# A change to a kernel

A Trainium2 kernel in Tile for eight cores. Each change is traced through the code before it is run; then its result is given, and at the end why.

## The inputs

From the reference program:

~~~python
kernel_name = 'mk_hybrid_d1_jaxref_r8_4b864a'
~~~

The reference program's inputs, by name, type and shape, before any split over the cores:

~~~text
L0_attn_a_hidden_states: bfloat16 [32, 256, 128]
L0_attn_a_Wq: bfloat16 [128, 128]
L0_attn_a_bq: bfloat16 [128]
L0_attn_a_Wk: bfloat16 [128, 128]
L0_attn_a_bk: bfloat16 [128]
L0_attn_a_Wv: bfloat16 [128, 128]
L0_attn_a_bv: bfloat16 [128]
L0_attn_a_rel_bias: bfloat16 [32, 16]
L0_attn_b_qkv_proj: bfloat16 [384, 128]
L0_attn_b_qkv_bias: bfloat16 [384]
L0_attn_b_out_proj: bfloat16 [128, 128]
L0_attn_b_out_bias: bfloat16 [128]
L0_ffn_sg: bfloat16 [352, 128]
L0_ffn_su: bfloat16 [352, 128]
L0_ffn_sd: bfloat16 [128, 352]
L0_ffn_rg: bfloat16 [7, 352, 128]
L0_ffn_ru: bfloat16 [7, 352, 128]
L0_ffn_rd: bfloat16 [7, 128, 352]
L0_ffn_wr: bfloat16 [7, 128]
L0_ffn_rb: bfloat16 [7]
~~~

## The kernel

This version passes the check below. Parts that the changes do not touch are left out, as marked.

~~~python
import numpy as np
import ml_dtypes
import concourse.bass as bass
import concourse.tile as tile
from concourse import mybir
from contextlib import ExitStack
BF = mybir.dt.bfloat16
F16 = mybir.dt.float16
F32 = mybir.dt.float32
ACT = mybir.ActivationFunctionType
ALU = mybir.AluOpType
AX = mybir.AxisListType
PSUM = bass.MemoryType.PSUM
SCALE = 8.0 ** -0.5
GROUPS = [list(range(8))]
# ... lines 16 to 28 left out
def _const_table():
# ... lines 30 to 33 left out
    def add(name, arr):
        nonlocal pos
        full = np.zeros((128, arr.shape[1]), np.float32)
        full[:arr.shape[0]] = arr
        cols[name] = (pos, pos + arr.shape[1])
        pos += arr.shape[1]
        parts.append(full)
# ... lines 41 to 55 left out
def kernel(tc, ins, outs):
    nc = tc.nc
    out = outs[0]
    I = {k.replace("L0_", ""): v for k, v in ins.items()}
    with ExitStack() as es:
        cp = es.enter_context(tc.tile_pool(name="const", bufs=1))
        wp = es.enter_context(tc.tile_pool(name="work", bufs=2))
        sp = es.enter_context(tc.tile_pool(name="small", bufs=4))
        tiles = {}
        def T(name, shape, dt):
            if name not in tiles:
                tiles[name] = cp.tile(shape, dt, name=name)
            return tiles[name]
        xin = I["attn_a_hidden_states"]
        x_bf = T("x_bf", [128, 2, 2, 2, 128], BF)
        cst, col = _const_table()
        cdram = nc.inline_tensor(cst.astype(np.float16), name="ctab")
        idram = nc.inline_tensor(np.eye(128).astype(ml_dtypes.bfloat16), name="itab")
        ctab = T("ctab_sb", [128, cst.shape[1]], F16)
        identb = T("identb", [128, 128], BF)
        relb = T("relb", [128, 16], BF)
        nc.gpsimd.memset(relb[:], 0.0)
        wqkv = T("wqkv", [128, 3, 128], BF)
        bqk = T("bqk", [128, 2], BF)
        bv_bc = T("bv_bc", [128, 128], BF)
        rb_bc = T("rb_bc", [128, 7], BF)
# ... lines 82 to 98 left out
        nc.gpsimd.dma_start(out=rb_bc[:], in_=I["ffn_rb"].rearrange("(o h) -> o h", o=1).broadcast_to([128, 7]))
        nc.gpsimd.dma_start(out=bo_bc[:], in_=I["attn_b_out_bias"].rearrange("(o h) -> o h", o=1).broadcast_to([128, 128]))
        def C(name, rows=128):
            a, b = col[name]
            return ctab[0:rows, a:b]
        ident, flip, onehot, onesB, hones = C("ident"), C("flip"), C("onehot", 32), C("onesB"), C("hones")
# ... lines 105 to 122 stand in the diff
        uT = T("uT", [128, 8, 352], BF)
        wbT = T("wbT", [128, 384], BF)
        woT = T("woT", [128, 128], BF)
        dnat = T("dnat", [128, 22, 128], BF)
        dT = T("dT", [128, 22, 128], BF)
        def load_weights(after):
            L = []
            tr = lambda o, i: L.append(nc.sync.dma_start_transpose(out=o, in_=i))
            ld = lambda o, i: L.append(nc.sync.dma_start(out=o, in_=i))
            R = I["ffn_rd"]
            S = I["ffn_sd"]
            ld(wr_n[:], I["ffn_wr"][:, :])
            tr(gT[:, 0:1, :], I["ffn_sg"][:, :])
            tr(gT[:, 1:8, :].rearrange("h e i -> h (e i)").unsqueeze(1), I["ffn_rg"].rearrange("e i h -> (e i) h"))
            tr(uT[:, 0:1, :], I["ffn_su"][:, :])
            tr(uT[:, 1:8, :].rearrange("h e i -> h (e i)").unsqueeze(1), I["ffn_ru"].rearrange("e i h -> (e i) h"))
            ld(dnat[:, 0:2, :].rearrange("p a b -> p (a b)"), S[:, 0:256])
            ld(dnat[:, 2:16, :].rearrange("p (e c) i -> p e (c i)", c=2), R[:, :, 0:256].rearrange("e h i -> h e i"))
            ld(dnat[:, 16:20, 64:128], R[0:7:2, :, 256:320].rearrange("e h i -> h e i"))
            ld(dnat[:, 17:20, 0:64], R[1:7:2, :, 256:320].rearrange("e h i -> h e i"))
            ld(dnat[:, 16, 0:64], S[:, 256:320])
            for k in range(1, 4):
                ld(dnat[:, 20:22, 32 * k:32 * k + 32], R[k - 1:7:4, :, 320:352].rearrange("e h i -> h e i"))
            ld(dnat[:, 20, 0:32], S[:, 320:352])
            ld(dnat[:, 21, 0:32], R[3, :, 320:352])
            tr(wbT[:].unsqueeze(1), I["attn_b_qkv_proj"][:, :])
            tr(woT[:].unsqueeze(1), I["attn_b_out_proj"][:, :])
            ld(bbn[:], I["attn_b_qkv_bias"].rearrange("(i c) -> i c", c=3))
            for x in L:
                if after is not None:
                    order(x, after)
        def order(later, earlier):
            tc.add_manual_dep(later.ins, earlier.ins.name, mybir.DependencyInfo(mybir.DependencyClass.NoSync, mybir.DependencyReason.DATA),
                              reason="queue order")
        bbn = T("bbn", [128, 3], BF)
# ... lines 158 to 176 stand in the diff
            st = sp.tile([128, n, 6], F32, name="ln_st", tag=f"ln_st{n}")
            mv = sp.tile([128, n, 2], F32, name="ln_mv", tag=f"ln_mv{n}")
            rs = sp.tile([128, n], F32, name="ln_rs", tag=f"ln_rs{n}")
            ve = sp.tile([128, n], F32, name="ln_ve", tag=f"ln_ve{n}")
            for i in range(n):
                nc.vector.bn_stats(out=st[:, i, :], in_=src(tiles[i]))
            for i in range(n):
                nc.vector.bn_aggr(out=mv[:, i, :], in_=st[:, i, :])
            nc.vector.tensor_scalar_add(out=ve[:], in0=mv[:, :, 1], scalar1=1e-5)
            pw = nc.gpsimd.tensor_tensor(out=rs[:], in0=ve[:], in1=negh[:, 0:n], op=ALU.pow)
            yield pw
            yield None
            for i in range(n):
                (eng or nc.vector).tensor_scalar(out=dst[:, tiles[i], :], in0=src(tiles[i]), scalar1=mv[:, i, 0:1], scalar2=rs[:, i:i + 1],
                                                 op0=ALU.subtract, op1=ALU.mult)
            yield None
        def ffn_prep(which, hf, t0, nt, xsrc, ready, pm, nd, by_dma=False):
            N = nt * 128
            xnt = wp.tile([128, nt, 128], F16, name="xnt", tag=f"xnt{nt}")
            src = lambda i: xsrc[:, hf * 4 + t0 + i, :]
            for pr in range(nt // 2):
                while not ready(t0 // 2 + pr):
# ... lines 199 to 204 stand in the diff
            yield
            xT = wp.tile([128, N], F16, name="xT", tag=f"xT{nt}")
            nc.vector.tensor_copy(out=xT[:], in_=pt[:].rearrange("p a b -> p (a b)"))
# ... lines 208 to 216 stand in the diff
            nc.vector.tensor_tensor(out=lg[:, :, 0:7], in0=pl[:], in1=rb_f[:].unsqueeze(1).broadcast_to([128, nt, 7]), op=ALU.add)
            mx = sp.tile([128, nt, 8], F32, name="mx", tag=f"mx{nt}")
            for t in range(nt):
                nc.vector.max(out=mx[:, t, :], in_=lg[:, t, :])
            df = sp.tile([128, nt], F32, name="df", tag=f"df{nt}")
            nc.vector.tensor_tensor(out=df[:], in0=mx[:, :, 0], in1=mx[:, :, 1], op=ALU.subtract)
            th = sp.tile([128, nt], F32, name="th", tag=f"th{nt}")
            nc.scalar.activation(out=th[:], in_=df[:], func=ACT.Tanh, scale=0.5)
            k1 = sp.tile([128, nt, 8], F32, name="k1", tag=f"k1{nt}")
            nc.vector.tensor_tensor(out=k1[:], in0=lg[:], in1=mx[:, :, 0:1].broadcast_to([128, nt, 8]), op=ALU.is_ge)
# ... lines 227 to 232 stand in the diff
            nc.vector.tensor_tensor(out=k2[:], in0=k2[:], in1=w2[:].unsqueeze(2).broadcast_to([128, nt, 8]), op=ALU.mult)
# ... lines 234 to 239 stand in the diff
                    nc.tensor.transpose(pw[:, t, :], wc[:, t, :], ident)
                yield
                wT = wp.tile([8, N], F16, name="wT8", tag="wT8")
                nc.vector.tensor_copy(out=wT[:], in_=pw[:].rearrange("p a b -> p (a b)"))
                wd = nc.dram_tensor(f"wd{which}{hf}{int(len(drams))}", [8, N], F16)
                drams.append(wd)
# ... lines 246 to 250 left out
                for i in range(7):
                    nc.gpsimd.tensor_tensor(out=xw[:, i + 1, :], in0=xT[:], in1=wb[:, i, :], op=ALU.mult)
                st[which, hf, t0][2][0] = 7
                return
            wt = wtp[which][hf][:, t0:t0 + nt]
            nc.vector.tensor_tensor(out=wt.rearrange("p t (r k) -> p t k r", r=4)[:, :, 0:2, :],
# ... lines 257 to 262 stand in the diff
            yield
            wT = wp.tile([128, N], F16, name="wT", tag=f"wT{nt}")
            nc.vector.tensor_copy(out=wT[:], in_=pw[:].rearrange("p a b -> p (a b)"))
            pbs = {}
            def bcast(i):
                r, k = i % 4, i // 4
# ... lines 269 to 275 stand in the diff
                    bcast(i + 1)
                if i < nd:
                    nc.vector.tensor_tensor(out=xw[:, i + 1, :], in0=xT[:], in1=pbs[i][:], op=ALU.mult)
                else:
                    wb = wp.tile([128, N], F16, name="wb", tag=f"wb{nt}")
                    nc.scalar.copy(out=wb[:], in_=pbs[i][:])
                    nc.gpsimd.tensor_tensor(out=xw[:, i + 1, :], in0=xT[:], in1=wb[:], op=ALU.mult)
                st[which, hf, t0][2][0] = i + 1
                yield
        CHUNKS = [0, 1, 2, 3, 4, 5, 16, 6, 7, 17, 8, 9, 20, 10, 11, 18, 12, 13, 14, 15, 19, 21]
        def up(dst, w, ci, xs):
            if ci < 16:
                nc.tensor.matmul(dst, lhsT=w[:, ci // 2, ci % 2 * 128:ci % 2 * 128 + 128], rhs=xs(ci // 2))
                return
            n, e0, i0 = (2, 2 * (ci - 16), 256) if ci < 20 else (4, 4 * (ci - 20), 320)
# ... lines 291 to 297 stand in the diff
            acc = ps.tile([128, nt, 128], F32, name="acc", tag="acc")
            pend = []
            top = lambda ci: ci // 2 if ci < 16 else 2 * (ci - 16) + 1 if ci < 20 else 4 * (ci - 20) + 3
            def down(ci, hh):
                for t in range(nt):
                    nc.tensor.matmul(acc[:, t, :], lhsT=hh[:, t * 128:(t + 1) * 128], rhs=dT[:, ci, :],
                                     start=(ci == CHUNKS[0] and t == 0), stop=True, skip_group_check=True)
            for ci in CHUNKS:
                bg(0)
                while have[0] < top(ci):
                    bg(2)
                x = ps.tile([128, 2, 512], F32, name="gu", tag="x")
# ... lines 310 to 320 stand in the diff
                else:
                    nc.vector.tensor_tensor(out=hh[:], in0=sg[:], in1=u, op=ALU.mult)
# ... lines 323 to 328 stand in the diff
            nc.vector.tensor_tensor(out=dst, in0=acc[:], in1=xsrc[:, hf * 4 + t0:hf * 4 + t0 + nt, :], op=ALU.add)
        xn = T("xn", [128, 2, 2, 2, 128], F16)
        xres = T("xres", [128, 2, 4, 128], F32)
# ... lines 332 to 401 stand in the diff
                o = 0
                for s in srcs:
                    n = s.shape[0]
                    nc.tensor.transpose(pw[:, o:o + n], s, identb[0:n, 0:n])
                    o += n
# ... lines 407 to 414 stand in the diff
                for i, (bp, r, j) in enumerate(grp):
                    h = 4 * r + j
                    if bp not in pvt:
                        pvt[bp] = [psM.tile([128, 2, 16, 9], F32, name="pvo", tag="acc"), 0]
                    o, cnt = pvt[bp]
                    for bb in range(2):
                        for kc in range(2):
                            c0 = bb * 256 + (1 - kc) * 128
                            v = Vx[:, bp, bb, h, :] if hf == 1 and kc == 0 and not safe else Vt[:, bp, kc, bb, h, :]
                            nc.tensor.matmul(o[:, bb, h, :], lhsT=pt_[:, i, c0:c0 + 128], rhs=v,
                                             start=(cnt == 0 and bb == 0 and kc == 0), stop=True, skip_group_check=True)
                    pvt[bp][1] += 1
                    if pvt[bp][1] == 16:
                        rc = sp.tile([128, 2, 16], F32, name="rc", tag="rc")
                        nc.vector.reciprocal(out=rc[:], in_=o[:, :, :, 8])
                        at = wp.tile([128, 2, 16, 8], F32, name="at", tag="at")
                        nc.vector.tensor_tensor(out=at[:], in0=o[:, :, :, 0:8],
                                                in1=rc[:].unsqueeze(3).broadcast_to([128, 2, 16, 8]), op=ALU.mult)
                        nc.vector.tensor_tensor(out=x1[:, hf * 4 + 2 * bp:hf * 4 + 2 * bp + 2, :], in0=at[:].rearrange("p a h d -> p a (h d)"),
                                                in1=xres[:, hf, 2 * bp:2 * bp + 2, :], op=ALU.add)
                        x1_ready.add((hf, bp))
            prev = None
            for grp in groups:
                n = len(grp)
                pT = wp.tile([128, 2, 512], BF, name="pT", tag="pT", bufs=3)
                if not safe:
                    sc = psM.tile([128, 2, 512], F32, name="sc", tag="x")
# ... lines 442 to 477 stand in the diff
                            nc.tensor.matmul(sq[:, hf, :], lhsT=toep[:, r, j, :], rhs=flip, start=False, stop=True, skip_group_check=True)
                            nm = sp.tile([128, 1], F32, name="nm", tag="nm")
                            nc.vector.tensor_reduce(out=nm[:], in_=sq[:], axis=AX.XY, op=ALU.max)
                            nc.vector.tensor_scalar_mul(out=nm[:], in0=nm[:], scalar1=-1.0)
                            pq_ = wp.tile([128, 2, 128], BF, name="pq_", tag="pq_")
                            nc.scalar.activation(out=pq_[:], in_=sq[:], func=ACT.Exp, bias=nm[:])
                            pp = psM.tile([128, 2, 128], BF, name="pp", tag="m")
                            for kc in range(2):
# ... lines 486 to 493 stand in the diff
                inc = cc.remote_dma_broadcast_einops(x2r[hf][:], x2s[hf][:], remote_sem=recv, rearrange="R (S p) t f -> S (R p) t f")
                cc.wait_inc(recv, inc, acquire=[x2r[hf][:]])
        def attn_b(hf, safe, psM, extra):
            mt = lambda shape, dt, name: psM.tile(shape, dt, name=name, tag="m")
# ... lines 498 to 503 stand in the diff
            yield
# ... lines 505 to 510 stand in the diff
            Xm = wp.tile([128, 4, 32, 16], F16, name="Xm", tag="Xm")
            pk = mt([128, 512], F32, "pkb")
            nc.tensor.matmul(pk[:], lhsT=wbT[:, 1:384:3], rhs=xbT[:])
            pq = mt([128, 512], F32, "pqb")
            nc.tensor.matmul(pq[:], lhsT=wbT[:, 0:384:3], rhs=xbT[:])
            yield
            nc.scalar.activation(out=f2(Kb[:]), in_=pk[:], func=ACT.Identity, bias=bbf[:, 1:2])
# ... lines 518 to 524 stand in the diff
                                     start=(i == 0), stop=True, skip_group_check=True)
            for j in range(4):
                nc.vector.tensor_scalar_mul(out=Xm[:, j], in0=(QTb if safe else Kb)[:], scalar1=maskJ[:, j:j + 1])
                if j == 1:
# ... lines 529 to 533 left out
            def scores(rr):
# ... lines 535 to 541 left out
                for n in range(16):
                    for r in rr:
                        rs = slice(32 * r, 32 * r + 32)
                        nc.tensor.matmul(sr[r][:, :, n], lhsT=XmV[rs, :, n], rhs=(Kb if safe else QTb)[rs, :, n],
                                         tile_position=(32 * r, 0), start=(n == 0), stop=True, skip_group_check=True)
            def exps(rr):
                for r in rr:
# ... lines 549 to 552 left out
                    sv = sr[r].rearrange("p m n -> p n m")
                    nc.vector.tensor_reduce(out=mx_[:], in_=sv, axis=AX.X, op=ALU.max)
                    e1 = wp.tile([128, 16, 32], F32, name="e1", tag="e1")
                    nc.vector.tensor_tensor(out=e1[:], in0=sv, in1=mx_[:].unsqueeze(2).broadcast_to([128, 16, 32]), op=ALU.subtract)
                    e2 = wp.tile([128, 16, 32], BF, name="e2", tag="e2")
                    nc.scalar.activation(out=e2[:], in_=e1[:], func=ACT.Exp)
                    e3 = wp.tile([128, 16, 32], BF, name="e3", tag="e3")
# ... lines 560 to 566 stand in the diff
                vb(1)
                yield
                exps([0, 1])
                vb(2)
                vb(3)
                yield
                scores([2, 3])
                yield
                exps([2, 3])
            else:
# ... lines 577 to 592 stand in the diff
                for r in range(4):
                    for nn in range(4):
                        nc.tensor.matmul(po_[t // 2][32 * nn:32 * nn + 32, t % 2, r, :], lhsT=PT[:, r, :, 4 * t + nn], rhs=Vbd[hf][:, 4 * t + nn, r, :],
                                         tile_position=(0, 32 * nn), start=(t % 2 == 0 and r == 0), stop=True, skip_group_check=True)
# ... lines 597 to 608 left out
            pt = mt([128, 4, 128], F16, "ptO")
# ... lines 610 to 616 left out
            px = mt([128, 4, 128], F32, "px")
            for i in range(4):
                nc.tensor.matmul(px[:, i, :], lhsT=outT[:, i * 128:(i + 1) * 128], rhs=woT[:])
            yield
# ... lines 621 to 643 stand in the diff
            nc.tensor.matmul(pbo[:], lhsT=bbn[:, 2:3].broadcast_to([128, 128]), rhs=woT[:])
            yield
            nc.vector.tensor_tensor(out=bot[:], in0=pbo[:], in1=bo_bc[:], op=ALU.add)
            yield
        def forward(safe):
            k = int(safe)
# ... lines 650 to 652 left out
            queue = []
            def bg(n=1):
                for _ in range(n):
                    while queue:
                        try:
                            next(queue[0])
                            break
                        except StopIteration:
                            queue.pop(0)
# ... lines 662 to 720 stand in the diff
~~~

## The check

Each version is built for the chip and then run in the instruction-level simulator with its race detector on. The run must end, and the outputs must be finite and agree with the reference within bounds. A version can fail by a data race, a semaphore race, a deadlock, NaN or inf, wrong values, a read of memory that it has not written, or a refusal by the build. The simulator fills memory that was never written with NaN and refuses most reads of bytes that still belong to an earlier tile. Tile gives a tile its slot at its first write; tiles of one tag take their slots in the order in which the code first writes them, while other ready work may be reordered; a deadlock over slots is found when the kernel is built. The race detector takes semaphore waits and drains, with what follows from them, as order. Queue order serves between TensorE's matmuls and transposes, except in the row-tile case below; on another engine it does not order a compute instruction's write after an earlier compute instruction's read, whatever the distance. It also counts as data races, when nothing orders them, two engines on one PSUM bank and 32-partition quadrant, reads included; two matmuls from different row tiles of one tiling mode into one bank and quadrant; and two Pool instructions in which different Q7 cores both read or both write the same 16 partitions, the cores being counted from each operand's start partition. A wait on an engine's compute instruction covers its earlier compute instructions. Most reads of SBUF or PSUM bytes last written under another tensor's name are refused, padding included.

## Change 1, to the kernel above

~~~diff
--- before.py
+++ after.py
@@ -105,18 +105,13 @@
         oh31, ohc = C("oh31", 32), C("ohc", 32)
         sel = C("sel").rearrange("p (k c) -> p k c", k=2)
         bqkf = T("bqkf", [128, 2], F32)
-        nc.vector.tensor_copy(out=bqkf[:], in_=bqk[:])
         maskJ = T("maskJ", [128, 4], F32)
-        nc.vector.tensor_copy(out=maskJ[:], in_=C("maskJ"))
+        maskH = T("maskH", [128, 16], F32)
         rb_f = T("rb_f", [128, 7], F32)
-        nc.gpsimd.tensor_copy(out=rb_f[:], in_=rb_bc[:])
         negh = T("negh", [128, 8], F32)
         nc.gpsimd.memset(negh[:], -0.5)
         toep = T("toep", [128, 4, 4, 128], F16)
         toc = T("toc", [128, 4, 4, 32], F16)
-        nc.gpsimd.memset(toc[:], 0.0)
-        toz = T("toz", [128, 32], F16)
-        nc.gpsimd.memset(toz[:], 0.0)
         ec = T("ec", [128, 16], F32)
         Vx = T("Vx", [128, 2, 2, 16, 9], F16)
         gT = T("gT", [128, 8, 352], BF)
@@ -158,19 +153,25 @@
         won = T("won", [128, 128], BF)
         wrT = T("wrT", [128, 7], BF)
         Vt = T("Vt", [128, 2, 2, 2, 16, 9], F16)
-        nc.gpsimd.memset(Vt[:, :, :, :, :, 8:9], 1.0)
         drams = []
         wtp = [[T(f"wtp{a}{b}", [128, 4, 128], F16) for b in range(2)] for a in range(2)]
         Vbd = [T(f"Vbd{a}", [128, 16, 4, 36], F16) for a in range(2)]
         bnd = T("bnd", [128, 4, 2, 16], BF)
         def bound(ps, tag, q, k, c):
+            sqs = []
+            for i, src in enumerate((q, k)):
+                sq = wp.tile([128, 512], BF, name="sq", tag="sq", bufs=4)
+                nc.gpsimd.tensor_tensor(out=sq[:], in0=src, in1=src, op=ALU.mult)
+                sqs.append(sq)
+            for _ in range(8):
+                yield
             pn = ps.tile([128, 2, 4, 16], F32, name="pn", tag=tag)
-            for i, src in enumerate((q, k)):
-                sq = wp.tile([128, 512], BF, name="sq", tag="sq")
-                nc.gpsimd.tensor_tensor(out=sq[:], in0=src, in1=src, op=ALU.mult)
+            for i, sq in enumerate(sqs):
                 for t in range(4):
                     nc.tensor.matmul(pn[:, i, t, :], lhsT=sq[:, t * 128:(t + 1) * 128], rhs=hones, start=(i == 0 and t == 0), stop=True,
                                      skip_group_check=True)
+            yield
+            yield
             nc.vector.tensor_reduce(out=bnd[:, c], in_=pn[:].rearrange("p a t h -> p a h t"), axis=AX.X, op=ALU.max)
         def ln_steps(src, tiles, dst, eng=None):
             n = len(tiles)
@@ -199,6 +200,8 @@
                     yield
                 for _ in ln_steps(src, [2 * pr, 2 * pr + 1], xnt):
                     yield
+            yield
+            yield
             pt = pm.tile([128, nt, 128], F16, name="ptf", tag="m")
             for t in range(nt):
                 nc.tensor.transpose(pt[:, t, :], xnt[:, t, :], ident)
@@ -208,9 +211,11 @@
             xw = wp.tile([128, 8, N], F16, name="xw", tag=f"xw{nt}")
             st[which, hf, t0] = (xT, xw, [0])
             yield
+            yield
             pl = pm.tile([128, nt, 7], F32, name="pl", tag="m")
             for t in range(nt):
                 nc.tensor.matmul(pl[:, t, :], lhsT=xT[:, t * 128:(t + 1) * 128], rhs=wrT[:], start=(t == 0), stop=True, skip_group_check=True)
+            yield
             yield
             lg = sp.tile([128, nt, 8], F32, name="lg", tag=f"lg{nt}")
             nc.vector.memset(lg[:, :, 7:8], -1e30)
@@ -227,6 +232,7 @@
             k2 = sp.tile([128, nt, 8], F32, name="k2", tag=f"k2{nt}")
             nc.vector.tensor_tensor(out=k2[:], in0=lg[:], in1=mx[:, :, 1:2].broadcast_to([128, nt, 8]), op=ALU.is_ge)
             yield
+            yield
             w2 = sp.tile([128, nt], F32, name="w2", tag=f"w2{nt}")
             nc.vector.tensor_scalar(out=w2[:], in0=th[:], scalar1=-0.5, scalar2=0.5, op0=ALU.mult, op1=ALU.add)
             nc.vector.tensor_tensor(out=k1[:], in0=k1[:], in1=th[:].unsqueeze(2).broadcast_to([128, nt, 8]), op=ALU.mult)
@@ -234,6 +240,7 @@
             if by_dma:
                 wc = sp.tile([128, nt, 8], F16, name="wc", tag=f"wc{nt}")
                 nc.vector.tensor_tensor(out=wc[:], in0=k1[:], in1=k2[:], op=ALU.add)
+                yield
                 yield
                 pw = pm.tile([8, nt, 128], F16, name="pwT", tag="m")
                 for t in range(nt):
@@ -257,6 +264,7 @@
                                     in0=k1[:].rearrange("p t (k r) -> p t k r", k=2),
                                     in1=k2[:].rearrange("p t (k r) -> p t k r", k=2), op=ALU.add)
             yield
+            yield
             pw = pm.tile([128, nt, 128], F16, name="pwT", tag="m")
             for t in range(nt):
                 nc.tensor.transpose(pw[:, t, :], wt[:, t, :], ident)
@@ -269,7 +277,9 @@
                 pbs[i] = pm.tile([128, N], F32, name="pb", tag="m")
                 nc.tensor.matmul(pbs[i][:], lhsT=sel[32 * r:32 * r + 32, k, :], rhs=wT[32 * r:32 * r + 32, :], tile_position=(32 * r, 0))
             yield
+            yield
             bcast(0)
+            yield
             yield
             for i in range(7):
                 if i < 6:
@@ -291,7 +301,7 @@
             m = 128 // n
             for k in range(n):
                 nc.tensor.matmul(dst[m * k:m * k + m, :], lhsT=w[:, e0 + k, i0:i0 + m], rhs=xs(e0 + k), tile_position=(0, m * k))
-        def ffn_half(which, hf, t0, nt, xsrc, dst, ps, bg):
+        def ffn_half(which, hf, t0, nt, xsrc, dst, ps, bg, carry, off):
             xT, xw, have = st[which, hf, t0]
             N = nt * 128
             xu = lambda e: xT[:] if e == 0 else xw[:, e, :]
@@ -310,11 +320,13 @@
                 g, u = x[:, 0, 0:N], x[:, 1, 0:N]
                 up(g, gT, ci, lambda e: xT[:])
                 up(u, uT, ci, xu)
+                while carry:
+                    carry.pop()()
                 sg = wp.tile([128, N], F16, name="sg", tag=f"sg{nt}", bufs=4)
                 nc.scalar.activation(out=sg[:], in_=g, func=ACT.Silu)
                 bg(1)
                 hh = wp.tile([128, N], F16, name="hh", tag=f"hh{nt}", bufs=6)
-                if CHUNKS.index(ci) % 5 == 3:
+                if off and CHUNKS.index(ci) % 5 == 3:
                     ub = wp.tile([128, N], F16, name="ub", tag=f"ub{nt}")
                     nc.scalar.copy(out=ub[:], in_=u)
                     nc.gpsimd.tensor_tensor(out=hh[:], in0=sg[:], in1=ub[:], op=ALU.mult)
@@ -323,6 +335,7 @@
                 pend.append((ci, hh))
                 if len(pend) > 3:
                     down(*pend.pop(0))
+                bg(3)
             while pend:
                 bg(2)
                 down(*pend.pop(0))
@@ -332,70 +345,114 @@
         x1 = T("x1", [128, 8, 128], F32)
         xnT = T("xnT", [128, 2, 512], F16)
         QT = T("QT", [128, 2, 2, 2, 128], F16)
-        Km = T("Km", [128, 4, 2, 2, 2, 128], F16)
+        Km = T("Km", [128, 16, 2, 2, 2, 128], F16)
         x2s = [T(f"x2s{h}", [128, 4, 128], F32) for h in range(2)]
         x2r = [T(f"x2r{h}", [128, 4, 128], F32) for h in range(2)]
         x3 = T("x3", [128, 8, 128], F32)
-        y = T("y", [128, 2, 4, 128], BF)
+        y = [T(f"y{h}", [128, 4, 128], BF) for h in range(2)]
         bot = T("bot", [128, 128], F32)
         bbf = T("bbf", [128, 3], F32)
-        gath = nc.dram_tensor("gath", [32, 256, 128], BF)
+        gaths = [nc.dram_tensor(f"gath{h}", [32, 128, 128], BF) for h in range(2)]
         f2 = lambda a: a.rearrange("p a b -> p (a b)")
         jobs = [(wrT[:], [wr_n[:]])]
         for c0 in range(0, 22, 8):
             c1 = min(22, c0 + 8)
             jobs.append((dT[:, c0:c1, :].rearrange("p a b -> p (a b)"), [dnat[:, i, :] for i in range(c0, c1)]))
-        with tc.tile_pool(name="ps0", bufs=2, space=PSUM) as ps0:
-            for c in range(4):
-                pf = ps0.tile([128, 32, 16], F32, name="pf", tag="t")
-                for q in range(32):
-                    nc.tensor.matmul(pf[:, q, :], lhsT=onehot[:, c * 32 + q:c * 32 + q + 128], rhs=relb[0:32], start=(q == 0), stop=True,
-                                     skip_group_check=True)
-                nc.scalar.copy(out=toep[:, :, :, c * 32:c * 32 + 32].rearrange("p r j q -> p q (r j)"), in_=pf[:])
-            pf = ps0.tile([32, 32, 16], F32, name="pfc", tag="t")
+        pool = es.enter_context(tc.tile_pool(name="psum", bufs=2, space=PSUM))
+        bufs = {"m": 2, "acc": 2, "x": 2}
+        class Ps:
+            def tile(self, shape, dt, name, tag):
+                return pool.tile(shape, dt, name=name, tag=tag, bufs=bufs[tag])
+        ps = Ps()
+        kbs = [T(f"kb{bp}", [128, 512], F16) for bp in range(2)]
+        def toep_block(c):
+            pf = ps.tile([128, 32, 16], F32, "pf", "m")
+            for q in range(32):
+                nc.tensor.matmul(pf[:, q, :], lhsT=onehot[:, c * 32 + q:c * 32 + q + 128], rhs=relb[0:32], start=(q == 0), stop=True,
+                                 skip_group_check=True)
+            nc.scalar.copy(out=toep[:, :, :, c * 32:c * 32 + 32].rearrange("p r j q -> p q (r j)"), in_=pf[:])
+        def ln_pair(bp):
+            xv = x_bf[:, bp].rearrange("p a b f -> p (a b) f")
+            for _ in zip(*(ln_steps(lambda i: xv[:, i, :], pr, xn[:, bp].rearrange("p a b f -> p (a b) f")) for pr in ([0, 1], [2, 3]))):
+                yield
+        def x_transposed(bp):
+            pt = ps.tile([128, 512], F16, "pt", "acc")
+            for t in range(4):
+                nc.tensor.transpose(pt[:, t * 128:(t + 1) * 128], xn[:, bp, t // 2, t % 2, :], ident)
+            yield
+            nc.vector.tensor_copy(out=xnT[:, bp, :], in_=pt[:])
+        def project(bp, tag):
+            pk = ps.tile([128, 512], F32, "pk", tag)
+            nc.tensor.matmul(pk[:], lhsT=wqkv[:, 1, :], rhs=xnT[:, bp, :])
+            yield
+            nc.scalar.activation(out=kbs[bp][:], in_=pk[:], func=ACT.Identity, bias=bqkf[:, 1:2])
+            pq = ps.tile([128, 512], F32, "pq", tag)
+            nc.tensor.matmul(pq[:], lhsT=wqkv[:, 0, :], rhs=xnT[:, bp, :])
+            yield
+            qv = QT[:, bp].rearrange("p a b f -> p (a b f)")
+            nc.vector.tensor_scalar(out=qv, in0=pq[:], scalar1=bqkf[:, 0:1], scalar2=SCALE, op0=ALU.add, op1=ALU.mult)
+            pv = ps.tile([128, 512], F32, "pvv", tag)
+            for t in range(4):
+                nc.tensor.matmul(pv[:, t * 128:(t + 1) * 128], lhsT=xnT[:, bp, t * 128:(t + 1) * 128], rhs=wqkv[:, 2, :])
+            yield
+            nc.scalar.copy(out=Vt[:, bp, :, :, :, 0:8].rearrange("p a b h d -> p (a b) h d"), in_=pv[:].rearrange("p (t h d) -> p t h d", t=4, h=16))
+            yield
+            nc.vector.tensor_tensor(out=Vx[:, bp], in0=Vt[:, bp, 0], in1=ec[:].unsqueeze(1).unsqueeze(3).broadcast_to([128, 2, 16, 9]),
+                                    op=ALU.mult)
+        def mask_keys(bp, h):
+            nc.vector.tensor_scalar_mul(out=Km[:, h, bp].rearrange("p a b f -> p (a b f)"), in0=kbs[bp][:], scalar1=maskH[:, h:h + 1])
+        def run(gen):
+            for _ in gen:
+                pass
+        def first_pair():
+            run(ln_pair(0))
+            nc.vector.tensor_copy(out=bqkf[:], in_=bqk[:])
+            nc.vector.tensor_copy(out=maskH[:], in_=hones)
+            nc.gpsimd.memset(toc[:], 0.0)
+            nc.gpsimd.memset(Vt[:, :, :, :, :, 8:9], 1.0)
+            for c in range(3):
+                toep_block(c)
+            run(x_transposed(0))
+            toep_block(3)
+            pf = ps.tile([32, 32, 16], F32, "pfc", "m")
             for q in range(32):
                 nc.tensor.matmul(pf[:, q, :], lhsT=ohc[:, q:q + 32], rhs=relb[0:32], start=(q == 0), stop=True, skip_group_check=True)
-            nc.scalar.copy(out=toc[0:32].rearrange("p r j q -> p q (r j)"), in_=pf[:])
-            pe = ps0.tile([128, 16], F32, name="pe", tag="t")
+            pe = ps.tile([128, 16], F32, "pe", "m")
             nc.tensor.matmul(pe[:], lhsT=oh31, rhs=relb[0:32])
-            nc.scalar.activation(out=ec[:], in_=pe[:], func=ACT.Exp)
-            kbs = []
-            last_pow = None
-            for bp in range(2):
-                xv = x_bf[:, bp].rearrange("p a b f -> p (a b) f")
-                for pw in zip(*(ln_steps(lambda i: xv[:, i, :], pr, xn[:, bp].rearrange("p a b f -> p (a b) f")) for pr in ([0, 1], [2, 3]))):
-                    last_pow = pw[1] or last_pow
-                pt = ps0.tile([128, 512], F16, name="pt", tag="a")
-                for t in range(4):
-                    nc.tensor.transpose(pt[:, t * 128:(t + 1) * 128], xn[:, bp, t // 2, t % 2, :], ident)
-                nc.vector.tensor_copy(out=xnT[:, bp, :], in_=pt[:])
-                pk = ps0.tile([128, 512], F32, name="pk", tag="b")
-                nc.tensor.matmul(pk[:], lhsT=wqkv[:, 1, :], rhs=xnT[:, bp, :])
-                kb = wp.tile([128, 512], F16, name="kb", tag="kb")
-                nc.scalar.activation(out=kb[:], in_=pk[:], func=ACT.Identity, bias=bqkf[:, 1:2])
-                pq = ps0.tile([128, 512], F32, name="pq", tag="b")
-                nc.tensor.matmul(pq[:], lhsT=wqkv[:, 0, :], rhs=xnT[:, bp, :])
-                qv = QT[:, bp].rearrange("p a b f -> p (a b f)")
-                nc.vector.tensor_scalar(out=qv, in0=pq[:], scalar1=bqkf[:, 0:1], scalar2=SCALE, op0=ALU.add, op1=ALU.mult)
-                for j in range(4):
-                    nc.vector.tensor_scalar_mul(out=Km[:, j, bp].rearrange("p a b f -> p (a b f)"), in0=kb[:], scalar1=maskJ[:, j:j + 1])
-                pv = ps0.tile([128, 512], F32, name="pvv", tag="b")
-                for t in range(4):
-                    nc.tensor.matmul(pv[:, t * 128:(t + 1) * 128], lhsT=xnT[:, bp, t * 128:(t + 1) * 128], rhs=wqkv[:, 2, :])
-                nc.scalar.copy(out=Vt[:, bp, :, :, :, 0:8].rearrange("p a b h d -> p (a b) h d"), in_=pv[:].rearrange("p (t h d) -> p t h d", t=4, h=16))
-                kbs.append(kb)
-                nc.vector.tensor_tensor(out=Vx[:, bp], in0=Vt[:, bp, 0], in1=ec[:].unsqueeze(1).unsqueeze(3).broadcast_to([128, 2, 16, 9]),
-                                        op=ALU.mult)
-            load_weights(None)
+            for i, _ in enumerate(project(0, "x")):
+                if i == 0:
+                    for h in range(2):
+                        mask_keys(0, h)
+                if i == 2:
+                    nc.scalar.copy(out=toc[0:32].rearrange("p r j q -> p q (r j)"), in_=pf[:])
+                    nc.scalar.activation(out=ec[:], in_=pe[:], func=ACT.Exp)
+        def second_pair():
+            yield from ln_pair(1)
+            yield
+            yield
+            yield from x_transposed(1)
+            yield
+            yield
+            yield from project(1, "m")
+            yield
+            for h in range(2):
+                mask_keys(1, h)
+            nc.vector.tensor_copy(out=maskJ[:], in_=C("maskJ"))
+            nc.gpsimd.tensor_copy(out=rb_f[:], in_=rb_bc[:])
             for hf in range(2):
                 for b in range(4):
-                    order(nc.gpsimd.tensor_tensor(out=xres[:, hf, b, :], in0=x_bf[:, b // 2, hf, b % 2, :], in1=bv_bc[:], op=ALU.add), last_pow)
+                    nc.gpsimd.tensor_tensor(out=xres[:, hf, b, :], in0=x_bf[:, b // 2, hf, b % 2, :], in1=bv_bc[:], op=ALU.add)
+                yield
             for a in range(2):
                 for b in range(2):
-                    order(nc.gpsimd.memset(wtp[a][b][:], 0.0), last_pow)
-                order(nc.gpsimd.memset(Vbd[a][:], 0.0), last_pow)
+                    nc.gpsimd.memset(wtp[a][b][:], 0.0)
+            yield
+        def clear_values():
+            for a in range(2):
+                nc.gpsimd.memset(Vbd[a][:], 0.0)
                 for j in range(4):
                     nc.gpsimd.memset(Vbd[a][32 * j:32 * j + 32, :, :, 32 + j:33 + j], 1.0)
+                yield
         def weight_jobs(pm):
             for dst, srcs in jobs:
                 pw = pm.tile([128, 1024], BF, name="pw", tag="m")
@@ -407,8 +464,8 @@
                 yield
                 nc.vector.tensor_copy(out=dst, in_=pw[:, 0:o])
                 yield
-        def attn_a(hf, safe, psM):
-            banks = [(bp, r, j) for bp in range(2) for j in range(4) for r in range(4)]
+        def attn_a(hf, safe, psM, carry):
+            banks = [(bp, r, j) for bp in range(2) for r in range(4) for j in range(4)]
             groups = [banks[i:i + 2] for i in range(0, 32, 2)]
             pvt = {}
             def emit_pv(grp, pt_):
@@ -442,36 +499,43 @@
                     for u in range(4):
                         bb, kc = u // 2, 1 - u % 2
                         for i, (bp, r, j) in enumerate(grp):
-                            rs = slice(32 * r, 32 * r + 32)
-                            nc.tensor.matmul(sc[:, i, u * 128:u * 128 + 128], lhsT=Km[rs, j, bp, kc, bb, :], rhs=QT[rs, bp, hf, bb, :],
-                                             start=(u == 0), stop=False, tile_position=(32 * r, 0), skip_group_check=True)
+                            nc.tensor.matmul(sc[:, i, u * 128:u * 128 + 128], lhsT=Km[:, 4 * r + j, bp, kc, bb, :], rhs=QT[:, bp, hf, bb, :],
+                                             start=(u == 0), stop=False, skip_group_check=True)
                     for i, (bp, r, j) in enumerate(grp):
                         sv = sc[:, i, :].rearrange("p (b c) -> p b c", b=2)
-                        if True:
-                            corner = toc[:, r, j, :] if hf == 1 else toz[:]
-                            nc.tensor.matmul(sv[:, :, 128:160] if hf == 1 else sv[:, :, 0:32], lhsT=flip, rhs=corner.unsqueeze(1).broadcast_to([128, 2, 32]),
+                        if hf == 1:
+                            nc.tensor.matmul(sv[:, :, 128:160], lhsT=flip, rhs=toc[:, r, j, :].unsqueeze(1).broadcast_to([128, 2, 32]),
                                              start=False, stop=False, skip_group_check=True)
                         c0 = 128 * (1 - hf)
                         nc.tensor.matmul(sv[:, :, c0:c0 + 128], lhsT=flip, rhs=toep[:, r, j, :].unsqueeze(1).broadcast_to([128, 2, 128]),
                                          start=False, stop=True, skip_group_check=True)
                     nc.scalar.activation(out=pT[:, 0:n, :], in_=sc[:, 0:n, :], func=ACT.Exp)
+                    if hf == 0:
+                        for bp, r, j in groups[min(groups.index(grp) + 1, 15)]:
+                            h = 4 * r + j
+                            if h >= 2:
+                                mask_keys(bp, h)
                     yield
+                    while carry:
+                        carry.pop()()
                     if prev is not None:
                         emit_pv(*prev)
+                    yield
                 else:
                     yield
+                    while carry:
+                        carry.pop()()
                     if prev is not None:
                         emit_pv(*prev)
                     for i, (bp, r, j) in enumerate(grp):
-                        rs = slice(32 * r, 32 * r + 32)
                         for bb in range(2):
                             sq = psM.tile([128, 2, 128], F32, name="sq_", tag="m")
                             for kc in range(2):
-                                nc.tensor.matmul(sq[:, kc, :], lhsT=QT[rs, bp, hf, bb, :], rhs=Km[rs, j, bp, kc, bb, :],
-                                                 start=(kc == 0), stop=False, tile_position=(32 * r, 0), skip_group_check=True)
+                                nc.tensor.matmul(sq[:, kc, :], lhsT=QT[:, bp, hf, bb, :], rhs=Km[:, 4 * r + j, bp, kc, bb, :],
+                                                 start=(kc == 0), stop=False, skip_group_check=True)
                             if hf == 1:
                                 h = 4 * r + j
-                                nc.tensor.matmul(sq[0:32, 0, :], lhsT=toc[:, r, j, :], rhs=flip, start=False, stop=False, tile_position=(0, 0),
+                                nc.tensor.matmul(sq[0:32, 0, :], lhsT=toc[:, r, j, :], rhs=flip, start=False, stop=False,
                                                  skip_group_check=True)
                                 nc.tensor.matmul(sq[:, 0, :], lhsT=C("oh31"), rhs=relb[:, h:h + 1].broadcast_to([128, 128]), start=False, stop=False,
                                                  skip_group_check=True)
@@ -486,8 +550,7 @@
                                 nc.tensor.transpose(pp[:, 1 - kc, :], pq_[:, kc, :], identb[:])
                             nc.vector.tensor_copy(out=pT[:, i, bb * 256:bb * 256 + 256], in_=pp[:].rearrange("p a b -> p (a b)"))
                 prev = (grp, pT)
-            yield
-            emit_pv(*prev)
+            carry.append(lambda: emit_pv(*prev))
         def all_to_all(hf):
             with tc.collective(replica_groups=GROUPS, shared_outs=[x2r[hf][:]], sems=1) as cc:
                 (recv,) = cc.sems
@@ -498,6 +561,7 @@
             xb = wp.tile([128, 4, 128], F16, name="xb", tag="xnt")
             for _ in ln_steps(lambda i: x2r[hf][:, i, :], [0, 1, 2, 3], xb):
                 yield
+            yield
             ptb = mt([128, 4, 128], F16, "ptb")
             for t in range(4):
                 nc.tensor.transpose(ptb[:, t, :], xb[:, t, :], ident)
@@ -505,6 +569,7 @@
             xbT = wp.tile([128, 512], F16, name="xbT", tag="xbT")
             nc.vector.tensor_copy(out=xbT[:], in_=f2(ptb[:]))
             xbn = xbT[:].rearrange("h (l n) -> h l n", n=16)
+            yield
             yield
             QTb = wp.tile([128, 32, 16], F16, name="QTb", tag="QTb")
             Kb = wp.tile([128, 32, 16], F16, name="Kb", tag="Kb")
@@ -518,7 +583,7 @@
             nc.vector.tensor_scalar(out=f2(QTb[:]), in0=pq[:], scalar1=bbf[:, 0:1], scalar2=SCALE, op0=ALU.add, op1=ALU.mult)
             yield
             wv = wbT[:, 2:384:3].rearrange("e (r j d) -> e j r d", r=4, j=4)
-            pv = mt([128, 16, 4, 8], F32, "pvb")
+            pv = psM.tile([128, 16, 4, 8], F32, name="pvb", tag="acc")
             for i in range(16):
                 for j in range(4):
                     nc.tensor.matmul(pv[32 * j:32 * j + 32, i], lhsT=xbn[:, :, i], rhs=wv[:, j], tile_position=(0, 32 * j),
@@ -560,7 +625,7 @@
                     for n in range(16):
                         nc.vector.transpose(out=e3[:, n, :], in_=e2[:, n, :])
                     nc.vector.tensor_copy(out=PT[:, r].rearrange("p l n -> p n l"), in_=e3[:])
-            vb = lambda j: nc.scalar.copy(out=Vbd[hf][32 * j:32 * j + 32, :, :, 8 * j:8 * j + 8], in_=pv[32 * j:32 * j + 32])
+            vb = lambda j: (nc.scalar.copy if j < 2 else nc.vector.tensor_copy)(out=Vbd[hf][32 * j:32 * j + 32, :, :, 8 * j:8 * j + 8], in_=pv[32 * j:32 * j + 32])
             if extra is None:
                 scores([0, 1])
                 vb(0)
@@ -577,16 +642,20 @@
                 vb(0)
                 vb(1)
                 yield
-                vb(2)
-                vb(3)
                 scores([0, 1, 2, 3])
                 exps([0, 1, 2, 3])
-            yield
+                yield
+                vb(2)
+                yield
+                vb(3)
+            yield
+            bounds = []
             if not safe:
-                bound(psM, "m", f2(QTb[:]), f2(Kb[:]), 2 + hf)
+                bounds.append(bound(psM, "m", f2(QTb[:]), f2(Kb[:]), 2 + hf))
             x2b = wp.tile([128, 4, 128], F32, name="x2b", tag="x2b")
             for t in range(4):
                 nc.gpsimd.tensor_tensor(out=x2b[:, t, :], in0=x2r[hf][:, t, :], in1=bot[:], op=ALU.add)
+            yield
             yield
             po_ = [mt([128, 2, 4, 36], F32, "pob") for _ in range(2)]
             for t in range(4):
@@ -621,23 +690,26 @@
             nc.vector.tensor_tensor(out=x3[:, hf * 4:hf * 4 + 4, :], in0=px[:], in1=x2b[:], op=ALU.add)
             x3_ready.add(hf)
             yield
+            for b_ in bounds:
+                later.append(b_)
         def gather_out(hf):
-            gv = gath[:, :, :].rearrange("(t b) (h r p) f -> h b t r p f", b=4, h=2, r=8)
-            with tc.collective(replica_groups=GROUPS, shared_outs=[gath[:, hf * 128:hf * 128 + 128, :]], sems=4) as cc:
+            gath = gaths[hf]
+            gv = gath[:, :, :].rearrange("(t b) (r p) f -> b t r p f", b=4, r=8)
+            rows = lambda q: gath[:, :, :].rearrange("(t b) n f -> b t n f", b=4)[q]
+            with tc.collective(replica_groups=GROUPS, shared_outs=[gath[:, :, :]], sems=4) as cc:
                 for q in range(4):
-                    inc = cc.remote_dma_broadcast_einops(gv[hf, q], y[:, hf, q, :], remote_sem=cc.sems[q], repeat="R (t p) f -> S t R p f",
+                    inc = cc.remote_dma_broadcast_einops(gv[q], y[hf][:, q, :], remote_sem=cc.sems[q], repeat="R (t p) f -> S t R p f",
                                                          sizes={"t": 8, "p": 16})
-                    rows = lambda a: a.rearrange("(t b) (h n) f -> b h t n f", b=4, h=2)[q, hf]
-                    cc.wait_inc(cc.sems[q], inc, acquire=[rows(gath[:, :, :])])
+                    cc.wait_inc(cc.sems[q], inc, acquire=[rows(q)])
             for q in range(4):
-                rows = lambda a: a.rearrange("(t b) (h n) f -> b h t n f", b=4, h=2)[q, hf]
-                nc.sync.dma_start(out=rows(out[:, :, :]), in_=rows(gath[:, :, :]))
+                nc.sync.dma_start(out=out[:, :, :].rearrange("(t b) (h n) f -> b h t n f", b=4, h=2)[q, hf], in_=rows(q))
         st = {}
+        later = []
         x1_ready = set()
         x3_ready = set()
         def late_consts(psM):
             for bp in range(2):
-                bound(psM, "m", QT[:, bp].rearrange("p a b f -> p (a b f)"), kbs[bp][:], bp)
+                yield from bound(psM, "m", QT[:, bp].rearrange("p a b f -> p (a b f)"), kbs[bp][:], bp)
                 yield
             nc.vector.tensor_copy(out=bbf[:], in_=bbn[:])
             pbo = psM.tile([128, 128], F32, name="pbo", tag="m")
@@ -662,59 +734,56 @@
             def add(gen):
                 queue.append(gen)
                 return gen
-            bufs = {"m": 2, "acc": 2, "x": 2}
-            with tc.tile_pool(name=f"psM{k}", bufs=2, space=PSUM) as pool:
-                class Ps:
-                    def tile(self, shape, dt, name, tag):
-                        return pool.tile(shape, dt, name=name, tag=tag, bufs=bufs[tag])
-                ps = Ps()
-                def ffn(which, hf, t0, nt, xsrc, dst, hops, delay=0):
-                    while (which, hf, t0) not in st:
+            def ffn(which, hf, t0, nt, xsrc, dst, hops, delay=0, off=False):
+                while (which, hf, t0) not in st:
+                    bg()
+                count = [0]
+                def slot(i):
+                    if i == 0:
+                        count[0] += 1
+                    if i == 2:
                         bg()
-                    count = [0]
-                    def slot(i):
-                        if i == 0:
-                            count[0] += 1
-                        if i == 2:
-                            bg()
-                        elif count[0] > delay:
-                            bg(hops[i])
-                    ffn_half(which, hf, t0, nt, xsrc, dst, ps, slot)
-                def attn(gen, n):
-                    for _ in gen:
-                        bg(n)
-                x1r = lambda hf: (lambda pr: (hf, pr) in x1_ready)
-                x3r = lambda hf: (lambda pr: hf in x3_ready)
-                def warm(n):
-                    x = ps.tile([128, 2, 512], F32, "warm", "x")
-                    for i in range(n):
-                        nc.tensor.matmul(x[:, i % 2, :], lhsT=ident, rhs=ctab[:, 0:512])
-                if not safe:
-                    warm(30)
-                    add(weight_jobs(ps))
-                    add(late_consts(ps))
-                attn(attn_a(0, safe, ps), 1)
-                p = ffn_prep(0, 0, 0, 4, x1, x1r(0), ps, 7)
-                add(p)
-                add(ffn_prep(0, 1, 0, 4, x1, x1r(1), ps, 3, by_dma=True))
-                attn(attn_a(1, safe, ps), 2)
-                ffn(0, 0, 0, 4, x1, x2s[0][:], (1, 0))
-                while queue:
-                    bg()
-                all_to_all(0)
-                add(attn_b(0, safe, ps, lambda sh, dt, nm: ps.tile(sh, dt, nm, "x")))
-                add(ffn_prep(1, 0, 0, 4, x3, x3r(0), ps, 3))
-                ffn(0, 1, 0, 4, x1, x2s[1][:], (1, 1), 4)
-                all_to_all(1)
-                while (1, 0, 0) not in st:
-                    bg()
-                add(attn_b(1, safe, ps, lambda sh, dt, nm: ps.tile(sh, dt, nm, "x")))
-                add(ffn_prep(1, 1, 0, 4, x3, x3r(1), ps, 3, by_dma=True))
-                ffn(1, 0, 0, 4, x3, y[:, 0], (1, 1))
-                while queue:
-                    bg()
-                gather_out(0)
-                ffn(1, 1, 0, 4, x3, y[:, 1], (1, 0))
-                gather_out(1)
+                    elif count[0] > delay:
+                        bg(hops[min(i, 2)])
+                ffn_half(which, hf, t0, nt, xsrc, dst, ps, slot, carry, off)
+            def attn(gen, n):
+                for _ in gen:
+                    bg(n)
+            x1r = lambda hf: (lambda pr: (hf, pr) in x1_ready)
+            x3r = lambda hf: (lambda pr: hf in x3_ready)
+            extra = lambda sh, dt, nm: ps.tile(sh, dt, nm, "x")
+            carry = []
+            later.clear()
+            if not safe:
+                first_pair()
+                add(second_pair())
+                load_weights(None)
+                add(late_consts(ps))
+                add(clear_values())
+                add(weight_jobs(ps))
+            attn(attn_a(0, safe, ps, carry), 1)
+            queue.insert(0, ffn_prep(0, 0, 0, 4, x1, x1r(0), ps, 7)) if safe else add(ffn_prep(0, 0, 0, 4, x1, x1r(0), ps, 7))
+            add(ffn_prep(0, 1, 0, 4, x1, x1r(1), ps, 3, by_dma=True))
+            attn(attn_a(1, safe, ps, carry), 1)
+            ffn(0, 0, 0, 4, x1, x2s[0][:], (1, 1, 1))
+            while queue:
+                bg()
+            all_to_all(0)
+            add(attn_b(0, safe, ps, extra))
+            add(ffn_prep(1, 0, 0, 4, x3, x3r(0), ps, 3))
+            ffn(0, 1, 0, 4, x1, x2s[1][:], (1, 1, 1), 4, True)
+            all_to_all(1)
+            while (1, 0, 0) not in st:
+                bg()
+            add(attn_b(1, safe, ps, extra))
+            add(ffn_prep(1, 1, 0, 4, x3, x3r(1), ps, 3, by_dma=True))
+            ffn(1, 0, 0, 4, x3, y[0][:], (1, 1, 1), 4, True)
+            while queue:
+                bg()
+            for g in later:
+                add(g)
+            gather_out(0)
+            ffn(1, 1, 0, 4, x3, y[1][:], (1, 0, 0))
+            gather_out(1)
         with tc.manual_schedule(engines={mybir.EngineType.PE, mybir.EngineType.Activation, mybir.EngineType.DVE}):
             forward(False)
~~~

### Trace

1. The diff, in order.
 - Constants: the copies into `bqkf`, `maskJ`, `rb_f` and the memsets of `toc` and `Vt`'s ones column move later; `toz` goes; `maskH` [128,16] F32 is new.
 - `bound` becomes a generator, with `sq` at 4 buffers.
 - `ffn_prep` gains yields. `ffn_half` gains `carry`, `off` and `bg(3)`.
 - `Km` grows from 4 to 16 in its second dimension; `y` and `gath` split per half; `kbs` becomes two constant tiles.
 - `ps0` and `psM` become one PSUM pool: tags `m`, `acc`, `x`, 2 slots each.
 - The setup becomes `toep_block`, `ln_pair`, `x_transposed`, `project`, `mask_keys`, `first_pair`, `second_pair`, `clear_values`.
 - `attn_a`: full K=128 scores, head order by `r` then `j`, keys masked on the fly, last PV carried over.
 - `attn_b`: `pvb` moves to tag `acc`, `vb` is split between ScalarE and VectorE, bounds are deferred to `later`.
 - `gather_out` uses per-half DRAM tensors; `forward` is reordered.

2. PSUM space. `x` is [128,2,512] F32, 4 KiB, so two banks per slot and four in all; `m` and `acc` take two banks each. The total is 8 banks of 2 KiB, exactly the 16 KiB per partition that the Trainium skill gives. `pw` of 1024 bf16 is 2 KiB and `pvb` of 16*4*8 F32 is 2 KiB. Both fit a bank.

3. SBUF growth. `Km` goes from 4*8*128*2 = 8 KiB to 32 KiB, and `sq` adds 2 KiB. The full total cannot be formed with lines left out.

4. Meaning of the new score product. Formerly the contraction ran over rows 32r..32r+31 with `maskJ` selecting head j. Now it runs over all 128 rows with `Km[:, 4 * r + j]` masked by `maskH[:, h:h + 1]`, copied from `hones`. `hones` is the 16-column head selector of `bound`, whose table lines are left out. If column h marks rows 8h..8h+7, the product is the same, since 8(4r+j) = 32r+8j. Dropping the row `tile_position` also puts no two row tiles on the bank.

5. New reads of `kbs`. Who writes `kbs[bp]`, and when? The sole writer is in `project`: `nc.scalar.activation(out=kbs[bp][:], in_=pk[:], func=ACT.Identity, bias=bqkf[:, 1:2])`. Walk `project(0, "x")` under `for i, _ in enumerate(project(0, "x")):`.
 - First advance: `pk` tile, matmul into `pk`, then `yield`. The loop body runs with i = 0.
 - Second advance: the activation into `kbs[0]`, the `pq` matmul, `yield`; i = 1.
 - Third: `QT`, the `pv` matmuls, `yield`; i = 2.
 - Fourth: `Vt` copy, `yield`; i = 3. Then `Vx` and the end.

 The body says `if i == 0:` and then `for h in range(2): mask_keys(0, h)`. So at i = 0 VectorE is issued `nc.vector.tensor_scalar_mul(out=Km[:, h, bp]..., in0=kbs[bp][:], ...)` for h = 0 and 1, while the activation writing `kbs[0]` sits beyond the suspended `yield`.

6. Could something have written `kbs[0]` earlier? It is made by `kbs = [T(f"kb{bp}", [128, 512], F16) for bp in range(2)]`, a constant-pool tile with its own name, and no memset or DMA of it is printed. `first_pair` runs before `second_pair`, `late_consts` and `attn_a`; `project(0, ...)` is called once. The old `kb` work tile no longer exists. The omitted lines between are in the constant setup and in functions that precede `kbs`, and Python could not name the new tile there before its creation.

7. Could scheduling turn the order round? Dependencies are recorded in traced order: the read comes first, so the ScalarE write becomes a write-after-read and has to wait for the VectorE reads. `manual_schedule` also keeps VectorE in the written order. The read therefore precedes the write on every schedule. The tile has no slot at that read either, since a slot comes at the first write. Whether this shows as a refused read or as NaN filling, it is a read of unwritten memory.

8. Does a later `mask_keys` repair `Km[:, 0, 0]` and `Km[:, 1, 0]`? In `attn_a` the condition is `if h >= 2`, so heads 0 and 1 of pair 0 are never masked again. Group 0, `(0,0,0),(0,0,1)`, reads them at once.

9. The i = 2 branch: `toc` copy and `ec` are issued before the `Vt` copy and before `Vx`, which reads `ec`. That closes. The `pf` and `pe` tiles hold both `m` slots meanwhile, and `project(0, "x")` uses `x`, so no slot cycle arises.

10. The second pair. `second_pair` takes three steps in `ln_pair(1)`, two bare yields, one in `x_transposed`, two bare, four in `project(1, "m")`, one bare: 13 yields. Step 14 emits `mask_keys(1, h)`, after `kbs[1]` in step 10. `attn_a` gives two background steps per group, so 16 precede group 8, the first with bp = 1. Group 8 then masks group 9. The order holds here, unlike in `first_pair`.

11. Slots of `acc`. Writes go `pt`(0), `pvo`(0,0), `pt`(1), `pvo`(0,1), `pvo`(1,0), `pvo`(1,1), then the first FFN `acc`. The second half's last PV is carried and runs after the first `up`, ahead of the first `down`, so the FFN `acc` can take the slot of `pvo`(1,0). `pvb` shares the two slots with one FFN `acc` and is released by `vb(3)`. No cycle is found.

12. Deferred bounds. Two generators with ten yields each need 21 background steps; `ffn(1, 1, ...)` has 22 chunks giving one each at `bg(0)`, plus three in the tail. Both finish. `QTb` and `Kb` have two buffers for two halves, so the late reads still find their tiles.

13. Weighing. The premature read of `kbs[0]` occurs in setup, before any attention output, on every schedule; no other fault was found ahead of it. The forecast is a failure by a read of memory never written: `mask_keys(0, 0)` at i = 0 reads the tile one `yield` before its only writer.

Verdict before the run: it reads memory that it has not written, or goes out of bounds (chance of passing: 3 in 100).

### Result

The version read memory that it had not written, or went out of bounds.

~~~text
concourse.bass_interp.WorkerFailure: Worker process crashed during simulation: 1 (exit code 1), 2 (exit code 1), 3 (exit code 1), 4 (exit code 1), 5 (exit code 1), 6 (exit code 1), 7 (exit code 1), 8 (exit code 1)
Worker 1 raised RuntimeError: Attempt to read data for sbuf tensor kb0_174 (id: 56) accessed memory that's uninitialized
(The other workers' errors are in this exception's `raised`, and on stderr.)
~~~

## Trying a fix

Steps 5 to 8 found this fault. The message's `kb0_174` is `kbs[0]`, refused as uninitialized SBUF: `mask_keys(0, h)` runs at `i == 0`, before the Identity activation of the second advance. All eight workers stop there; step 10 clears `kbs[1]`.

~~~diff
--- before.py
+++ after.py
@@ -421,5 +421,5 @@
             nc.tensor.matmul(pe[:], lhsT=oh31, rhs=relb[0:32])
             for i, _ in enumerate(project(0, "x")):
-                if i == 0:
+                if i == 1:
                     for h in range(2):
                         mask_keys(0, h)
~~~

At `i == 1` the activation into `kbs[0]` has been traced, so both masking reads wait for it, and heads 0 and 1 are in `Km` before group 0. No tile, slot or byte is added, and VectorE waits only on ScalarE work already written. The second pair is masked at background step 14 of 16. What remains is a fault that the early stop hid: `hones` as mask rests on left-out lines, as do the deferred bounds. Chance of passing: 72 in 100.

The patched version passed the check.

The run confirms that moving both masking calls one advance later is enough for the check; the patched version was not run on a chip. The patch cures the fault: the reads now come after the activation that they need. It gives up no part of the change, and the check asks for no other mending. "All eight workers stop there" says more than the message: all eight exit with code 1, but only worker 1's error is printed.

## Why change 1 failed

Tile takes the order of accesses from the code as it issues them, and a suspended generator has issued only what stands before its `yield`. A read traced ahead of the sole writer is therefore never made to wait for it. Before the change, `kb` was written in straight-line code just above the `Km` masks.

A chip would be harmed as well, by the code's own dataflow: `Km` for heads 0 and 1 of the first pair would hold masked leftovers of SBUF, and the scores of the first group would be wrong (not run).

The trace in hindsight. The forecast was right, and by the real cause. Step 5 decided it; steps 6 to 8 excluded an earlier writer, a reordering and a later mask. The counts of step 10 hold: `ln_pair(1)` gives three yields, then two, one, two, four and one follow, which is 13, and the code after the thirteenth yield runs on advance 14. Step 6 is false where it puts all the omitted lines in the constant setup and in functions that precede `kbs`: lines are also left out of `attn_b` and at the head of `forward`, both after `kbs`, and those of `forward` run before `first_pair()`. The refused read shows that none of them had written the tile, so the step's conclusion stands.

Steps 3 and 4 rested on left-out lines: the SBUF total and the contents of `hones`. The patched version settles that the kernel fits and that those values serve the check. It bears out likewise, for the check, what step 11 found for the slots and step 12 for the deferred bounds, which the try still doubted.

To carry over. When straight-line setup becomes a generator whose driver acts on the yield index, list which instructions each advance has already issued, and check that every tile read in the driver's branch has been written by one of them, by code issued before the generator was started, or earlier in the branch itself.
